# A change to a kernel

A Trainium2 kernel in raw Bass. Each change is traced through the code before it is run; then its result is given, and at the end why.

## The inputs

From the reference program:

~~~python
kernel_name = 'mk_gnn_ffn_d4_gnn_r16_9f5d5f'
~~~

The reference program's inputs, by name, type and shape:

~~~text
x: float32 [625, 768]
src: int32 [10000]
dst: int32 [10000]
edge_type_3: int32 [10000]
node_type_3: int32 [625]
L0_gnn_t: float32 []
L0_gnn_W1: float32 [768, 1536]
L0_gnn_b1: float32 [1536]
L0_gnn_bn_gamma: float32 [1536]
L0_gnn_bn_beta: float32 [1536]
L0_gnn_bn_mean: float32 [1536]
L0_gnn_bn_var: float32 [1536]
L0_gnn_W2: float32 [1536, 768]
L0_gnn_b2: float32 [768]
L0_ffn_gate_w: float32 [8, 768]
L0_ffn_w1: float32 [8, 768, 192]
L0_ffn_b1: float32 [8, 192]
L0_ffn_w2: float32 [8, 192, 768]
L0_ffn_b2: float32 [8, 768]
L1_gnn_W1: float32 [768, 768]
L1_gnn_b1: float32 [768]
L1_gnn_W2: float32 [768, 768]
L1_gnn_b2: float32 [768]
L1_ffn_router_w: float32 [8, 768]
L1_ffn_w1: float32 [8, 128, 768]
L1_ffn_w2: float32 [8, 768, 128]
L2_gnn_W1: float32 [1024, 768]
L2_gnn_att_src1: float32 [8, 128]
L2_gnn_att_dst1: float32 [8, 128]
L2_gnn_b1: float32 [1024]
L2_gnn_W2: float32 [768, 1024]
L2_gnn_att_src2: float32 [1, 768]
L2_gnn_att_dst2: float32 [1, 768]
L2_gnn_b2: float32 [768]
L2_ffn_slot_params: float32 [768, 8, 4]
L2_ffn_scale: float32 []
L2_ffn_W_down: float32 [8, 768, 96]
L2_ffn_b_down: float32 [8, 96]
L2_ffn_W_up: float32 [8, 96, 768]
L2_ffn_b_up: float32 [8, 768]
L3_gnn_node_emb: float32 [3, 128]
L3_gnn_w_rel1: float32 [3, 896, 896]
L3_gnn_w_root1: float32 [896, 896]
L3_gnn_b1: float32 [896]
L3_gnn_w_rel2: float32 [3, 896, 768]
L3_gnn_w_root2: float32 [896, 768]
L3_gnn_b2: float32 [768]
L3_gnn_w_rel3: float32 [3, 768, 768]
L3_gnn_w_root3: float32 [768, 768]
L3_gnn_b3: float32 [768]
L3_ffn_gate_w: float32 [8, 768]
L3_ffn_w1: float32 [8, 768, 192]
L3_ffn_b1: float32 [8, 192]
L3_ffn_w2: float32 [8, 192, 768]
L3_ffn_b2: float32 [8, 768]
~~~

## The kernel

This version passes the check below. Parts that the changes do not touch are left out, as marked.

~~~python
import numpy as np
import concourse.bass as bass
import concourse.mybir as mybir
from concourse.alu_op_type import AluOpType as ALU
from contextlib import ExitStack
f32, f32r = mybir.dt.float32, mybir.dt.float32r
bf16, i16, i32, u32 = mybir.dt.bfloat16, mybir.dt.int16, mybir.dt.int32, mybir.dt.uint32
ACT = mybir.ActivationFunctionType
AX = mybir.AxisListType
P = 128
NODES, D = 625, 768
NT, TN = 5, 125
NP = NODES + 1
CH = [(0, 314), (314, 312)]
KD = D // P
EDGES = 10000
ET = EDGES // TN
HALF = NP // 2
FRACTION = 2.0 ** -12
SPAN = 16
SPANS = ET // SPAN
assert SPAN * SPANS == ET and SPAN * TN < 2048
ROUNDER = 1.5 * 2.0 ** 23
TYPE_DIM = 128
D1 = D + TYPE_DIM
K1 = D1 // P
RELS = 3
EXPERTS = 8
HEADS, HEAD_DIM = 8, 128
SLOTS = 32
# ... lines 31 to 37 stand in the diff
UP_UNITS = dict(g0=12, f0=12, f1=8, f3=12)
# ... lines 39 to 53 left out
FIRST_UNIT, at = {}, 0
for kind, key in SEQ_A + SEQ_B + SEQ_C:
# ... lines 56 to 60 left out
COLS, at = {}, 0
# ... lines 62 to 67 left out
def plan_groups():
    groups = []
    where = {}
    def add(label, idx, sem, value):
        where[label, idx] = len(groups)
        groups.append((sem, value))
    def several(label, n, sem, first=0, per=1):
# ... lines 75 to 95 left out
    def rows(c):
        for i in range(2):
            add("g2p_asT", 2 * c + i, "g2p_asT_read", 2 * c + i + 1)
        for i in range(4):
# ... lines 100 to 115 stand in the diff
    several("g0_xT", 2 * NT, "g0_xT_copied")
# ... lines 117 to 139 left out
    attention_groups("g2p", HEADS)
# ... lines 141 to 157 left out
    for key, k in (("g3a", K1), ("g3b", K1), ("g3c", KD)):
# ... lines 159 to 168 left out
def families():
    table = {}
    def family(kind, totals):
        base = 0
        for layer, total in totals:
            table[layer + "_" + kind] = (kind, base)
            base += total
    def each(layers, total):
        return [(s, total) for s in layers.split()]
# ... lines 178 to 181 left out
        for layer in "f0_x f1_x g2_x f2_x g3a_h g3b_h g3c_h f3_x".split():
# ... lines 183 to 186 left out
    family("T_pad", each("g0_x f0_x f1_x g2_x f2_x g3a_h g3b_h g3c_h f3_x", 2))
    for layer in "g0_x f0_x f1_x g2_x f2_x g3a_h g3b_h g3c_h f3_x".split():
# ... lines 189 to 195 stand in the diff
    family("bias_full", [("g0", 16), ("f0", 64), ("g1", 16), ("g1b", 16), ("g2", 16), ("f2", 16), ("g3a", 16),
                         ("g3b", 16), ("g3c", 16), ("f3", 64)])
# ... lines 198 to 201 left out
    for kind in ("rounded", "whole", "counted"):
        family(kind, each("A R0 R1", SPANS * NT))
    family("whole_added", each("A R0 R1", (SPANS - 1) * NT))
# ... lines 205 to 211 stand in the diff
        family(kind, [("g2p", n * HEADS), ("g2q", n)])
    family("asT_read", [("g2p", 8), ("g2q", 2)])
# ... lines 214 to 217 left out
def network(nc, x_in, edges_in, wa, wb, wc, cols_in, bias_in, rows_in, att_in, scalars_in, w_down_in,
            w_up_in, emb_in, types_in, out):
    ctx = ExitStack()
    with ctx:
        sems = {}
        def S(event):
            name = FAMILY.get(event, (event, 0))[0]
            if name not in sems:
                sems[name] = ctx.enter_context(nc.semaphore(name))
            return sems[name]
        def E(event, count):
            return S(event), count + FAMILY.get(event, (event, 0))[1]
# ... lines 230 to 241 left out
        def at_(name, shape, dt, off):
            return nc.alloc_sbuf_tensor_at(name, shape, dt, offset=off)
# ... lines 244 to 246 left out
        XT = region(2 * up32(K1 * NP * 4) + 64)
        HT = region(2 * 12 * NP * 4)
        NM = region(2 * NT * D1 * 4)
        xt_lo_off = XT + up32(K1 * NP * 4)
# ... lines 251 to 253 left out
        nm_hi = at_("nm_hi", [TN, NT, D1], f32r, NM)
        nm_lo = at_("nm_lo", [TN, NT, D1], f32r, NM + NT * D1 * 4)
        xn = at_("xn", [TN, NT, D], f32, HT)
        e_hi = at_("e_hi", [TN, NT, D], f32r, HT + 15360)
        e_lo = at_("e_lo", [TN, NT, D], f32r, HT + 30720)
        acc = at_("acc", [TN, NT, D1], f32, HT)
        rel = at_("rel", [TN, RELS, NT, NP], f32r, HT + 17920)
# ... lines 261 to 267 left out
        HD = HEAD_DIM + 2
        h1 = at_("h1", [TN, NT, HEADS, HD], f32, NM)
# ... lines 270 to 273 left out
        prob = [at_(f"prob{i}", [TN, NT, NP], f32, XT + i * up32(NT * NP * 4)) for i in range(2)]
        uB = [at_(f"uB{i}", [TN, 2, NP], f32, XT + 2 * up32(NT * NP * 4) + i * up32(2 * NP * 4)) for i in range(2)]
# ... lines 276 to 278 left out
        sp_hi = at_("sp_hi", [P, KD, SLOTS], f32r, XT + up32(KD * NP * 4))
        sp_lo = at_("sp_lo", [P, KD, SLOTS], f32r, xt_lo_off + up32(KD * NP * 4))
        adj = new("adj", [TN, NT, NP], f32r)
# ... lines 282 to 311 left out
        sp_tmp = at_("sp_tmp", [P, KD, SLOTS], f32, tmp_off)
        used_small = [0]
        def sm(n):
            a = used_small[0]
            used_small[0] += n
            assert used_small[0] <= SMALL
            return small[:, a:a + n]
        stats, moments, rstd = sm(NT * 12), sm(NT * 2), sm(NT)
        t_col, slot_scale, tiny, rounder, unrounder = (sm(1) for _ in range(5))
        dinv, rel_inv = sm(NT), sm(RELS * NT)
        peak, peak_all = sm(8), sm(2)
        bn_s, bn_b = sm(12), sm(12)
        iota8, rel_index = sm(8), sm(1)
        logit8, prob8, hot8, top8, idx8f = (sm(NT * 8) for _ in range(5))
# ... lines 326 to 332 stand in the diff
        asT = at_("asT", [2, NP], f32, gat_small)
        uT = at_("uT", [HEADS, NP], f32, gat_small + up32(NP * 4))
        vT = at_("vT", [HEADS, NP], f32, gat_small + 2 * up32(NP * 4))
        assert gat_small + 3 * up32(NP * 4) <= NM + 2 * NT * D1 * 4
        head_sel = at_("head_sel", [HEADS, HEADS, P], f32, ht_lo_off + 8 * NP * 4)
        uv = at_("uv", [TN, 2, NT, 8], f32, ht_lo_off + 8 * NP * 4 + 4096)
        asB = at_("asB", [TN, 2, NP], f32, tmp_off)
        mean = at_("mean", [TN, 2, NT, HEAD_DIM], f32, tmp_off)
# ... lines 341 to 347 left out
        def f2_new(name, shape):
            off = f2s[0]
            f2s[0] += up32(int(np.prod(shape[1:])) * 4)
            assert f2s[0] <= NM + 2 * NT * D1 * 4
            return at_(name, shape, f32, off)
# ... lines 353 to 355 left out
        logitsT, combineT = f2_new("logitsT", [SLOTS, NP]), f2_new("combineT", [SLOTS, NP])
        tildeT = f2_new("tildeT", [P, KD, SLOTS])
# ... lines 358 to 370 stand in the diff
        whole_parts = {"A": at_("whole_parts_A", [TN, NT, HALF], f32, HT + 52224),
                       "R": at_("whole_parts_R", [TN, NT, HALF], f32, xt_lo_off)}
# ... lines 373 to 377 left out
        def bank(label, i):
            return banks[WHERE[label, i] % 8]
        def col(name, i=None):
            a, b = COLS[name]
            return cols[:, a:b] if i is None else cols[:, a + i:a + i + 1]
        def await_group(engine, label, i):
            engine.wait_ge(*E("group_closed", WHERE[label, i] + 1))
        def f(ap):
            return ap.bitcast(f32)
# ... lines 387 to 501 left out
        def _(act):
            done = [0]
            def link(ins):
                done[0] += 1
                ins.then_inc(S("act_step"), 1)
                act.wait_ge(*E("act_step", done[0]))
# ... lines 508 to 514 left out
            def root_of_variance(s):
                act.wait_ge(*E(s + "_var", 1))
                act.activation(rstd[0:TN], rstd[0:TN], ACT.Sqrt).then_inc(S(s + "_std"), 1)
            def xT_high(label, k):
                for i in range(2 * NT):
                    n, (a, b) = i // 2, ((0, 4), (4, k))[i % 2]
                    await_group(act, label, i)
# ... lines 522 to 530 stand in the diff
                    ft, (c0, cn) = i // 2, CH[i % 2]
# ... lines 532 to 573 left out
            def expert_layer(s, tiles, func, biased):
                root_of_variance(s)
                xT_high(s + "_xT", KD)
                for c, (c0, cn) in enumerate(CH):
                    await_group(act, s + "_routerT", c)
                    act.activation(router_T[:, c0:c0 + cn], bank(s + "_routerT", c)[0:EXPERTS, 0:cn], ACT.Copy
                                   ).then_inc(S(s + "_routerT_read"), 1)
                act.wait_ge(*E(s + "_shifted", 1))
                act.activation(prob8[0:TN], prob8[0:TN], ACT.Exp).then_inc(S(s + "_exp"), 1)
                hidden(s, tiles, func, (lambda m: dict(bias=col(s + "_b1", m))) if biased else (lambda m: {}),
                       s + "_weighted")
# ... lines 585 to 617 left out
            for i in range(2 * NT):
                n, (a, b) = i // 2, ((0, 4), (4, KD))[i % 2]
                await_group(act, "g0_xT", i)
                act.activation(xT_full[:, a:b, n * TN:(n + 1) * TN],
                               bank("g0_xT", i)[:, 0:(b - a) * TN].rearrange("p (k n) -> p k n", n=TN),
                               ACT.Copy).then_inc(S("g0_xT_copied"), 1)
# ... lines 624 to 637 left out
            act.activation(dinv[0:TN], dinv[0:TN], ACT.Sqrt).then_inc(S("g1_dinv"), 1)
# ... lines 639 to 642 left out
            expert_layer("f0", 12, ACT.Gelu, True)
# ... lines 644 to 650 stand in the diff
            for i in range(2 * NT):
# ... lines 652 to 671 left out
            def attention(layer, heads):
                act.wait_ge(*E(layer + "_max_done", NT * heads))
                def head_out(h):
                    for i, (a, b) in enumerate(((0, 4), (4, NT))):
# ... lines 676 to 678 left out
                        act.activation(head_T[:, a * TN:b * TN], bank("g2p_outT", 2 * h + i)[:, 0:(b - a) * TN],
# ... lines 680 to 702 stand in the diff
            act.wait_ge(*E("g2p_scores", 8 * 2 * NT))
            act.dma_start(att[:, :, 0:D], att_in[2:4, 0:D].unsqueeze(0).to_broadcast([TN, 2, D])
                          ).then_inc(S("g2q_att_full"), 16)
            for i in range(2 * NT):
                n, c = i % NT, i // NT
                await_group(act, "g2b", i)
                act.activation(h2[:, n, c * 384:(c + 1) * 384], bank("g2b", i)[0:TN, 0:384], ACT.Copy
# ... lines 710 to 719 stand in the diff
            xT_high("f2_xT", KD)
# ... lines 721 to 731 left out
            fill_bias("g3a_bias_full", 4, D1)
# ... lines 733 to 746 stand in the diff
                    act.wait_ge(*E("g3a_acc", 2 * NT))
# ... lines 748 to 755 left out
        def _(dve):
            done = [0]
            def link(ins):
                done[0] += 1
                ins.then_inc(S("dve_step"), 1)
                dve.wait_ge(*E("dve_step", done[0]))
# ... lines 762 to 768 stand in the diff
                            last = node_stats(n, c)
                    link(last)
                for n in range(NT):
                    last = dve.bn_aggr(moments[0:TN, 2 * n:2 * n + 2], stats[0:TN, 12 * n:12 * n + 12])
                link(last)
                TS(rstd[0:TN], moments[0:TN].rearrange("p (n k) -> p n k", k=2)[:, :, 1], LN_EPS, None, ALU.add
# ... lines 775 to 780 stand in the diff
            def add_bias(s, n_cols=D):
# ... lines 782 to 788 left out
            def xT_low_half(label, k):
                clear_pad(label + "_pad")
                for i in range(2 * NT):
# ... lines 792 to 794 left out
                    TT(xT_lo[:, a:b, at], bank(label, i)[:, 0:(b - a) * TN].rearrange("p (k n) -> p k n", n=TN),
                       f(xT_hi[:, a:b, at]), ALU.subtract).then_inc(S(label + "_low"), 1)
            def nodes_low(width, src, high, low):
                for n in range(NT):
# ... lines 799 to 805 stand in the diff
                TT(dst_place[:], dst_place[:], edge[:, 1], ALU.add).then_inc(S("dst_split"), 1)
                TS(dst_adds[:], dst_adds[:], FRACTION - 1.0, 1.0, ALU.mult, ALU.add).then_inc(S("dst_split"), 1)
                dve.wait_ge(*E("dst_split", 3 * (sweeps[0][0] != "A") + 3))
                def hot(label, source, t, k):
                    TS(src_hot[:, k], iota[:, 0:NODES], source[:, bass.ds(t, 1)], None, ALU.is_equal
                       ).then_inc(S(label + "_hot"), 1)
                    TS(dst_hot[:, k], iota[:, 0:HALF + 1], dst_place[:, bass.ds(t, 1)], dst_adds[:, bass.ds(t, 1)],
                       ALU.is_equal, ALU.mult).then_inc(S(label + "_hot"), 1)
                def settle(label, target, span):
                    for s in range(NT):
                        i = span * NT + s
                        dve.wait_ge(*E(label + "_rounded", i + 1))
                        if span and (i >= NT + 4 or label == "R1"):
                            dve.wait_ge(*E(label + "_fraction_added", max(0, min(i - NT - 3, (SPANS - 2) * NT))))
                            if i - 4 >= (SPANS - 1) * NT:
                                dve.wait_ge(*E(label + "_fraction_summed", i - 3 - (SPANS - 1) * NT))
                        dst = fraction_parts[:, i % 4] if span else target[:, s, HALF:NP]
                        STT(dst, rounded[:, i % 2], -ROUNDER, bank(label, i)[0:TN, 0:HALF],
                            ALU.add, ALU.subtract).then_inc(S(label + "_counted"), 1)
# ... lines 825 to 829 left out
                for n, (label, source, target, span) in enumerate(spans):
                    first, used = span * SPAN, span * (SPAN - 1)
                    for t in range(OSLOTS):
                        if n:
                            before, last = spans[n - 1][0], spans[n - 1][3]
                            if t < OSLOTS - 1:
                                dve.wait_ge(*E(before + "_hot_used", last * (SPAN - 1) + SPAN - OSLOTS + t + 1))
                            else:
                                await_group(dve, before, last * NT + NT - 1)
                        hot(label, source, first + t, t)
# ... lines 840 to 845 stand in the diff
                            hot(label, source, q * OSLOTS + (first + k), k)
# ... lines 847 to 854 left out
            def add_to_nodes(s, label, factor=None, between=None):
                for i in range(2 * NT):
# ... lines 857 to 861 left out
                    else:
                        STT(x[:, n, at], bank(label, i)[0:TN, 0:384], factor[0:TN, n:n + 1], x[:, n, at],
                            ALU.mult, ALU.add).then_inc(S(s + "_x"), 1)
# ... lines 865 to 952 left out
            def expert_layer(s, tiles, measured=True):
                layer_norm(s, lambda n: xn[:, n], measured)
                dve.memset(cpad[:], 0.0).then_inc(S(s + "_cpad_clear"), 1)
                dve.memset(f(cT_hi[:, NODES:NP]), 0.0).then_inc(S(s + "_cT_pad"), 1)
                dve.memset(f(cT_lo[:, NODES:NP]), 0.0).then_inc(S(s + "_cT_pad"), 1)
                xT_low_half(s + "_xT", KD)
                route(s)
                hidden_low(s, tiles, True)
                add_to_nodes(s, s + "_down")
# ... lines 962 to 1007 left out
            for j in range(2 * KD + 1):
                if j < 2 * KD:
                    (c0, cn), ft = CH[j % 2], j // 2
                    at, T, R = slice(c0, c0 + cn), tmp[:, j % 2, 0:cn], tmp[:, 2 + j % 2, 0:cn]
                    dve.wait_ge(*E("g0_den_read", j + 1))
                    link(dve.reciprocal(R, R))
                    TT(T, bank("g0_num", j)[:, 0:cn], R, ALU.mult).then_inc(S("g0_num_read"), 1)
# ... lines 1015 to 1026 left out
            dve.reciprocal(dinv[0:TN], dinv[0:TN]).then_inc(S("g1_deg_ready"), 1)
            for s in range(NT):
                at = slice(s * TN, (s + 1) * TN)
                TT(adj[:, s, at], f(adj[:, s, at]), ident[0:TN, 0:TN], ALU.add).then_inc(S("self_loops"), 1)
            dve.wait_ge(*E("g0_residual", 2 * NT))
            dve.memset(bias8[:], 0.0).then_inc(S("f0_rows_clear"), 1)
# ... lines 1033 to 1043 stand in the diff
            messages_low("g1a", "g1a_agg", KD)
            dve.wait_ge(*E("g1b_bias_full", 16))
            for i in range(2 * NT + 1):
                if i < 2 * NT:
# ... lines 1048 to 1050 left out
                    STT(xn[:, n, at], bank("g1a", i)[0:TN, 0:384], dinv[0:TN, n:n + 1], bias[:, at],
                        ALU.mult, ALU.add).then_inc(S("g1a_read"), 1)
# ... lines 1053 to 1055 left out
                if i >= 1:
# ... lines 1057 to 1059 left out
                    TT(nm_lo[:, n, at], xn[:, n, at], f(nm_hi[:, n, at]), ALU.subtract).then_inc(S("g1b_nodes_low"), 1)
            messages_low("g1b", "g1b_agg", KD)
            await_group(dve, "g1b_agg", 2 * KD - 1)
            for s in range(NT):
                at = slice(s * TN, (s + 1) * TN)
                TT(adj[:, s, at], f(adj[:, s, at]), ident[0:TN, 0:TN], ALU.subtract).then_inc(S("no_self_loops"), 1)
# ... lines 1066 to 1075 left out
            dve.tensor_copy(head_sel[:], ident[0:8, 0:8].unsqueeze(2).to_broadcast([8, 8, P])).then_inc(S("head_sel"), 1)
# ... lines 1077 to 1118 left out
            def attention(layer, heads):
                dve.memset(uT[:, NODES:NP], 0.0).then_inc(S(layer + "_pads"), 1)
                dve.memset(vT[:, NODES:NP], 0.0).then_inc(S(layer + "_pads"), 1)
                TS(a_src5[0:TN], a_src[0:TN], 0.2, None, ALU.mult)
                dve.wait_ge(*E(layer + "_max_done", NT * heads))
# ... lines 1124 to 1130 left out
                for i in range(4):
                    dst, (a, b) = (uT, vT)[i // 2], ((0, 4), (4, NT))[i % 2]
                    await_group(dve, layer + "_uvT", i)
# ... lines 1134 to 1172 stand in the diff
            link(dve.memset(a_dst[0:TN], 0.0))
# ... lines 1174 to 1190 left out
            dve.wait_ge(*E("g2q_scores", 2))
# ... lines 1192 to 1197 stand in the diff
                    if i % 2 == 0:
                        link(TS(sum8[0:TN, n:n + 1], bank("g2q_agg", i)[0:TN, 384:385], 1e-16, None, ALU.add))
# ... lines 1200 to 1225 stand in the diff
                    dve.wait_ge(*E("f2_squared", n))
                dve.tensor_tensor_reduce(f2_junk[:], xn[:, n], xn[:, n], 1.0, 0.0, ALU.mult, ALU.add,
# ... lines 1228 to 1231 left out
            for n in range(NT):
                TS(xn[:, n], xn[:, n], sum8[0:TN, n:n + 1], None, ALU.mult).then_inc(S("f2_unit"), 1)
            for i in range(2 * NT):
# ... lines 1235 to 1237 left out
                TT(xT_lo[:, a:b, at], bank("f2_xT", i)[:, 0:(b - a) * TN].rearrange("p (k n) -> p k n", n=TN),
                   f(xT_hi[:, a:b, at]), ALU.subtract).then_inc(S("f2_xT_low"), 1)
# ... lines 1240 to 1283 left out
            TS(type_hot[:], node_type_i[:], rel_index[0:RELS], None, ALU.is_equal).then_inc(S("type_hot"), 1)
            for n in range(NT):
                await_group(dve, "g3_emb", n)
                dve.tensor_copy(acc[:, n, D:D1], bank("g3_emb", n)[0:TN, 0:TYPE_DIM]).then_inc(S("g3_emb_low"), 1)
# ... lines 1288 to 1292 left out
            for r in range(RELS - 1):
                last = TT(rel_source[:, r], rel_source[:, r], src_plus[:], ALU.mult)
            link(last)
# ... lines 1296 to 1313 stand in the diff
                    at = slice(n * TN, (n + 1) * TN)
# ... lines 1315 to 1320 stand in the diff
                    at = slice(c * width, (c + 1) * width)
                    await_group(dve, key + "_root", i)
                    TT(acc[:, n, at], bank(key + "_root", i)[0:TN, 0:width], bias[:, at], ALU.add
                       ).then_inc(S(key + "_acc"), 1)
                for r in range(RELS):
# ... lines 1326 to 1333 left out
                    dve.wait_ge(*E(key + "_acc", 2 * NT * (r + 1)))
                    for i in range(2 * NT):
                        n, c = i % NT, i // NT
                        at = slice(c * width, (c + 1) * width)
                        await_group(dve, f"{key}_rel{r}", i)
# ... lines 1339 to 1357 stand in the diff
                g = WHERE[label, i]
                if g >= 8:
                    pe.wait_ge(*E(*GROUPS[g - 8]))
                return banks[g % 8]
            closed = [0]
            def close(ins, label, i):
                assert WHERE[label, i] == closed[0], (label, i)
                closed[0] += 1
                ins.then_inc(S("group_closed"), 1)
            def three(dst, l_hi, l_lo, r_hi, r_lo, start, stop):
# ... lines 1368 to 1378 stand in the diff
                                            ident[0:TN, 0:TN])
                    close(last, label, i)
# ... lines 1381 to 1461 left out
            def expert_layer(s, tiles, gate):
# ... lines 1463 to 1580 left out
            pe.wait_ge(*E("head_sel", 1))
# ... lines 1582 to 1589 left out
            def attention(layer, heads, product):
                pe.wait_ge(*E(layer + "_uv", 2))
                for i in range(4):
# ... lines 1593 to 1595 left out
                        last = pe.transpose(dst[0:8, (n - a) * TN:(n - a + 1) * TN], uv[:, i // 2, n], ident[0:TN, 0:TN])
# ... lines 1597 to 1624 stand in the diff
                    close(last, "g2p_outT", 2 * h + i)
# ... lines 1626 to 1642 left out
            pe.wait_ge(*E("slots_split", 1))
# ... lines 1644 to 1703 left out
            for n in range(NT):
                dst = open_bank("g3_emb", n)
                close(pe.matmul(dst[0:TN, 0:TYPE_DIM], type_hot[:, n * TN:(n + 1) * TN], emb[:], start=True, stop=True),
                      "g3_emb", n)
# ... lines 1708 to 1714 stand in the diff
                pe.wait_ge(*E(key + "_nodes_low", NT))
                for r in range(RELS):
                    if key == "g3a":
                        if r == 0:
                            pe.wait_ge(*E("last_relation", NT))
# ... lines 1720 to 1748 left out
    for key, n in feeds.items():
# ... lines 1750 to 1791 left out
~~~

## The check

Each version is built for the chip and then run in the instruction-level simulator with its race detector on. The run must end, and the outputs must be finite and agree with the reference within bounds. A version can fail by a data race, a semaphore race, a deadlock, NaN or inf, wrong values, a read of memory that it has not written, or a refusal by the build. The simulator fills memory that was never written with NaN and refuses most reads of bytes that still belong to an earlier tile.

## Change 1, to the kernel above

~~~diff
--- before.py
+++ after.py
@@ -31,7 +31,7 @@
 SLOT_H = 96
 UNIT, UNIT_WIDE = 768, 896
 RING = 3
-SMALL = 592
+SMALL = 608
 EXPERT_LAG = 5
 LN_EPS = 1e-5
 FAR = -2.0 ** 100
@@ -100,16 +100,19 @@
             add("g2p_asB", 4 * c + i, "g2p_asB_read", 4 * c + i + 1)
     def attention_groups(layer, heads):
         several(layer + "_uvT", 4, layer + "_uvT_read")
+        def broadcast(h):
+            for i in range(4):
+                add(layer + "_uvB", 4 * h + i, layer + "_uvB_read", 4 * h + i + 1)
+        broadcast(0)
         for h in range(heads + 2):
-            if h < heads:
-                for i in range(4):
-                    add(layer + "_uvB", 4 * h + i, layer + "_uvB_read", 4 * h + i + 1)
+            if layer == "g2p" and 1 <= h <= heads:
+                for i in range(2):
+                    add("g2p_agg", 2 * (h - 1) + i, "g2p_mean", 2 * (h - 1) + i + 1)
+            if h + 1 < heads:
+                broadcast(h + 1)
             if layer == "g2p" and h >= 2:
                 for i in range(2):
                     add("g2p_outT", 2 * (h - 2) + i, "g2p_relu", 2 * (h - 2) + i + 1)
-            if layer == "g2p" and 1 <= h <= heads:
-                for n in range(NT):
-                    add("g2p_agg", NT * (h - 1) + n, "g2p_mean", NT * (h - 1) + n + 1)
     add("g0_maxT", 0, "g0_max_read", 1)
     add("g0_maxB", 0, "g0_maxB_read", 1)
     sweep("A")
@@ -189,7 +192,7 @@
         table[layer + "T_pad"] = table.pop(layer + "_T_pad")
     family("activated", [("g0", 24), ("f0", 24), ("f1", 16), ("f3", 24)])
     family("weighted", [("f0", 24), ("f1", 16), ("f3", 24)])
-    family("x", each("g0 f0 g1 f1 g2 f2", 2 * NT) + [("g3", NT), ("f3", 2 * NT)])
+    family("x", each("g0 f0 g1 f1 g2 f2 g3 f3", 2 * NT))
     for kind, n in (("routed", 1), ("routerT_read", 2), ("shifted", 1), ("exp", 1), ("probs", 1), ("combine", 1), ("cT_pad", 2), ("cT_high", NT),
                     ("combineT", NT), ("cpad_clear", 1)):
         family(kind, each("f0 f1 f3", n))
@@ -205,7 +208,7 @@
     family("fraction_added", each("A R0 R1", (SPANS - 2) * NT))
     family("fraction_summed", each("A R0 R1", NT))
     family("counts_ready", each("A R0 R1", NT))
-    family("nodes", each("g3b g3c", NT))
+    family("nodes", each("g3b g3c", 2 * NT))
     family("acc", each("g3a g3b g3c", 2 * NT * FEEDS))
     for kind, n in (("asB_read", 2), ("max_done", NT), ("uvB_read", 4), ("shift", NT), ("leaky", NT), ("powers", 1),
                     ("prob", 1)):
@@ -326,7 +329,7 @@
         sum8, run8 = sm(NT), sm(8)
         sel8 = sm(SLOTS)
         a_src, a_dst, a_src5, a_max = (sm(NT * 8) for _ in range(4))
-        no_edge = sm(NT)
+        no_edge, slot_sum = sm(NT), sm(KD * 4)
         a_part = sm(NT * 4)
         idx8 = new("idx8", [P, NT * 8], u32)
         emb = at_("emb", [RELS, TYPE_DIM], f32, tmp_off + 3200)
@@ -358,13 +361,13 @@
         slot_hidden = f2_new("slot_hidden", [SLOT_H, EXPERTS, 4])
         hidden_diag = f2_new("hidden_diag", [SLOT_H, EXPERTS * 36])
         slot_out = f2_new("slot_out", [SLOTS, D])
-        slot_sum, col_peak, col_sum = f2_new("slot_sum", [P, KD * 4]), f2_new("col_peak", [TN, NT]), f2_new("col_sum", [TN, NT])
+        col_peak, col_sum = f2_new("col_peak", [TN, NT]), f2_new("col_sum", [TN, NT])
         row_peak, row_sum = f2_new("row_peak", [SLOTS, 1]), f2_new("row_sum", [SLOTS, 1])
         f2_junk = f2_new("f2_junk", [TN, D])
         node_type_i = at_("node_type_i", [RELS, NODES], i32, tmp_off)
-        types = at_("types", [TN, ET], f32, NM)
-        src_plus = at_("src_plus", [TN, ET], f32, NM + 320)
-        rel_source = at_("rel_source", [TN, RELS - 1, ET], f32, NM + 640)
+        types = at_("types", [TN, ET], f32, xt_lo_off + 6400)
+        src_plus = at_("src_plus", [TN, ET], f32, xt_lo_off + 6400 + 320)
+        rel_source = at_("rel_source", [TN, RELS - 1, ET], f32, xt_lo_off + 6400 + 640)
         rounded = at_("rounded", [TN, 2, HALF], f32, tmp_off)
         fraction_parts = at_("fraction_parts", [TN, 4, HALF], f32, tmp_off + up32(2 * HALF * 4))
         assert up32(2 * HALF * 4) + 4 * HALF * 4 <= TSLOTS * CH[0][1] * 4
@@ -522,9 +525,9 @@
                     act.activation(xT_hi[:, a:b, n * TN:(n + 1) * TN],
                                    bank(label, i)[:, 0:(b - a) * TN].rearrange("p (k n) -> p k n", n=TN),
                                    ACT.Copy).then_inc(S(label + "_high"), 1)
-            def nodes_high(full, width, src, high):
+            def nodes_high(full, width, src, high, before=0):
                 for n in range(NT):
-                    act.wait_ge(*E(full, n + 1))
+                    act.wait_ge(*E(full, before + n + 1))
                     act.activation(nm_hi[:, n, 0:width], src[:, n, 0:width], ACT.Copy).then_inc(S(high), 1)
             def messages_high(key, label, k, first=0):
                 for i in range(2 * k):
@@ -644,7 +647,7 @@
             act.wait_ge(*E("f0_x", 2 * NT))
             fill_bias("g1_bias_full", 2, D)
             root_of_variance("g1")
-            nodes_high("g1_scaled_nodes", D, xn, "g1_nodes_high")
+            nodes_high("g1_xn", D, xn, "g1_nodes_high")
             act.wait_ge(*E("g1_bias_used", 1))
             fill_bias("g1b_bias_full", 1, D)
             messages_high("g1a", "g1a_agg", KD)
@@ -680,23 +683,26 @@
                                        ACT.Relu, bias=col("g2_b1", h)).then_inc(S("g2p_relu"), 1)
                     act.wait_ge(*E("g2p_relu", 2 * h + 2))
                     act.activation(hT_hi[:, h, 0:NODES], head_T[:], ACT.Copy).then_inc(S("g2p_high"), 1)
+                def logit_parts(h):
+                    for i in range(4):
+                        c0, cn = CH[i % 2]
+                        await_group(act, layer + "_uvB", 4 * h + i)
+                        act.activation(uB[h % 2][:, i // 2, c0:c0 + cn], bank(layer + "_uvB", 4 * h + i)[0:TN, 0:cn],
+                                       ACT.Copy).then_inc(S(layer + "_uvB_read"), 1)
+                logit_parts(0)
                 for h in range(heads + 2):
-                    if h < heads:
-                        for i in range(4):
-                            c0, cn = CH[i % 2]
-                            await_group(act, layer + "_uvB", 4 * h + i)
-                            act.activation(uB[h % 2][:, i // 2, c0:c0 + cn], bank(layer + "_uvB", 4 * h + i)[0:TN, 0:cn],
-                                           ACT.Copy).then_inc(S(layer + "_uvB_read"), 1)
                     if 1 <= h <= heads:
                         act.wait_ge(*E(layer + "_leaky", NT * h))
                         act.activation(prob[(h - 1) % 2][:], prob[(h - 1) % 2][:], ACT.Exp).then_inc(S(layer + "_powers"), 1)
                     if h < heads:
                         act.wait_ge(*E(layer + "_uvB_read", 4 * h + 4))
                         if h >= 2:
-                            await_group(act, "g2p_agg", NT * (h - 2) + NT - 1)
+                            await_group(act, "g2p_agg", 2 * (h - 2) + 1)
                         for s in range(NT):
                             act.activation(prob[h % 2][:, s], uB[h % 2][:, 0], ACT.Identity,
                                            bias=a_src[0:TN, 8 * s + h:8 * s + h + 1]).then_inc(S(layer + "_shift"), 1)
+                    if h + 1 < heads:
+                        logit_parts(h + 1)
                     if layer == "g2p" and h >= 2:
                         head_out(h - 2)
             attention("g2p", HEADS)
@@ -710,10 +716,10 @@
                                ).then_inc(S("g2_h2"), 1)
             rows_broadcast("g2q", 0, 1)
             attention("g2q", 1)
+            act.wait_ge(*E("slots_squared", 1))
+            act.activation(slot_sum, slot_sum, ACT.Sqrt).then_inc(S("slots_norm"), 1)
             act.wait_ge(*E("g2_bias_used", 1))
             act.dma_start(bias8[0:8, :], rows_in[8:16, :]).then_inc(S("f2_bias_full"), 16)
-            act.wait_ge(*E("slots_squared", 1))
-            act.activation(slot_sum[:], slot_sum[:], ACT.Sqrt).then_inc(S("slots_norm"), 1)
             root_of_variance("f2")
             act.wait_ge(*E("f2_squared", NT))
             act.activation(sum8[0:TN], sum8[0:TN], ACT.Sqrt).then_inc(S("f2_norm"), 1)
@@ -733,14 +739,16 @@
             act.dma_start(node_type_i[:], types_in.to_broadcast([RELS, NODES])).then_inc(S("types_loaded"), 16)
             act.dma_start(emb[:], emb_in).then_inc(S("emb_loaded"), 16)
             root_of_variance("g3")
+            nodes_high("g3_emb_low", D1, acc, "g3a_nodes_high")
             for r in range(RELS - 1):
                 for span in range(SPANS):
                     counts(f"R{r}", rel[:, r], span)
                 second_half(f"R{r}", rel[:, r])
             for key, k, full, prev in (("g3a", K1, "g3_emb_low", None), ("g3b", K1, "g3b_nodes", "g3a"),
                                        ("g3c", KD, "g3c_nodes", "g3b")):
-                nodes_high(full, k * P, acc, key + "_nodes_high")
                 xT_high(key + "_hT", k)
+                if key != "g3a":
+                    nodes_high(full, k * P, acc, key + "_nodes_high", NT)
                 for r in range(RELS):
                     messages_high(key, f"{key}_agg{r}", k)
                 if key == "g3a":
@@ -762,7 +770,7 @@
             TT, TS, STT = dve.tensor_tensor, dve.tensor_scalar, dve.scalar_tensor_tensor
             def node_stats(n, c):
                 return dve.bn_stats(stats[0:TN, 12 * n + 6 * c:12 * n + 6 * c + 6], x[:, n, c * 384:(c + 1) * 384])
-            def layer_norm(s, dst, measured=False):
+            def layer_norm(s, dst, measured=False, factor=None):
                 if not measured:
                     for n in range(NT):
                         for c in range(2):
@@ -775,6 +783,8 @@
                    ).then_inc(S(s + "_var"), 1)
                 dve.wait_ge(*E(s + "_std", 1))
                 link(dve.reciprocal(rstd[0:TN], rstd[0:TN]))
+                if factor is not None:
+                    link(TT(rstd[0:TN], rstd[0:TN], factor[0:TN], ALU.mult))
                 for n in range(NT):
                     TS(dst(n), x[:, n], moments[0:TN, 2 * n:2 * n + 1], rstd[0:TN, n:n + 1], ALU.subtract, ALU.mult
                        ).then_inc(S(s + "_xn"), 1)
@@ -799,7 +809,7 @@
                     dve.wait_ge(*E(high, n + 1))
                     TT(nm_lo[:, n, 0:width], src[:, n, 0:width], f(nm_hi[:, n, 0:width]), ALU.subtract
                        ).then_inc(S(low), 1)
-            def one_hots(sweeps):
+            def one_hots(sweeps, behind=None):
                 link(TS(dst_adds[:], edge[:, 1], float(HALF), None, ALU.is_ge))
                 TS(dst_place[:], dst_adds[:], -float(HALF), None, ALU.mult).then_inc(S("dst_split"), 1)
                 dve.wait_ge(*E("dst_split", 3 * (sweeps[0][0] != "A") + 1))
@@ -840,6 +850,8 @@
                     if n:
                         before, _, its_target, last = spans[n - 1]
                         settle(before, its_target, last)
+                        if behind:
+                            behind(n)
                     with dve.Fori(1, SPAN // OSLOTS) as q:
                         for k in range(OSLOTS):
                             dve.wait_ge(*E(label + "_hot_used", q * OSLOTS + (k - OSLOTS + 1 + used)))
@@ -1033,11 +1045,8 @@
             hidden_low("g0", 12, False)
             add_to_nodes("g0", "g0d")
             expert_layer("f0", 12)
-            layer_norm("g1", lambda n: xn[:, n], True)
             dve.wait_ge(*E("g1_dinv", 1))
-            for n in range(NT):
-                dve.wait_ge(*E("g1_xn", n + 1))
-                TS(xn[:, n], xn[:, n], dinv[0:TN, n:n + 1], None, ALU.mult).then_inc(S("g1_scaled_nodes"), 1)
+            layer_norm("g1", lambda n: xn[:, n], True, dinv)
             nodes_low(D, xn, "g1_nodes_high", "g1_nodes_low")
             dve.wait_ge(*E("g1_bias_full", 16))
             add_bias("g1")
@@ -1134,39 +1143,42 @@
                     dve.tensor_copy(dst[:, a * TN:b * TN], bank(layer + "_uvT", i)[0:8, 0:(b - a) * TN]
                                     ).then_inc(S(layer + "_uvT_read"), 1)
                 def head_mean(h):
+                    parts = ((0, 3), (3, NT))
                     total = prob8[0:TN, NT * h:NT * h + NT]
-                    for n in range(NT):
-                        i = NT * h + n
-                        await_group(dve, "g2p_agg", i)
-                        TS(total[:, n:n + 1], bank("g2p_agg", i)[0:TN, HEAD_DIM:HEAD_DIM + 1], 1e-16, None, ALU.add
-                           ).then_inc(S("g2p_sum"), 1)
-                    dve.wait_ge(*E("g2p_sum", NT * (h + 1)))
+                    def sums(i):
+                        a, b = parts[i]
+                        return bank("g2p_agg", 2 * h + i)[0:TN, 0:(b - a) * (HEAD_DIM + 1)].rearrange(
+                            "p (n d) -> p n d", d=HEAD_DIM + 1)
+                    for i, (a, b) in enumerate(parts):
+                        await_group(dve, "g2p_agg", 2 * h + i)
+                        TS(total[:, a:b], sums(i)[:, :, HEAD_DIM], 1e-16, None, ALU.add).then_inc(S("g2p_sum"), 1)
+                    dve.wait_ge(*E("g2p_sum", 2 * h + 2))
                     link(dve.reciprocal(total, total))
                     if h >= 2:
                         await_group(dve, "g2p_outT", 2 * (h - 2) + 1)
-                    for n in range(NT):
-                        i = NT * h + n
-                        TS(mean[:, h % 2, n], bank("g2p_agg", i)[0:TN, 0:HEAD_DIM], total[:, n:n + 1], None, ALU.mult
+                    for i, (a, b) in enumerate(parts):
+                        TT(mean[:, h % 2, a:b], sums(i)[:, :, 0:HEAD_DIM],
+                           total[:, a:b].unsqueeze(2).to_broadcast([TN, b - a, HEAD_DIM]), ALU.mult
                            ).then_inc(S("g2p_mean"), 1)
                 def head_low(h):
                     dve.wait_ge(*E("g2p_high", h + 1))
                     TT(hT_lo[:, h, 0:NODES], head_T[:], f(hT_hi[:, h, 0:NODES]), ALU.subtract).then_inc(S("g2p_low"), 1)
-                for h in range(heads + 2):
+                for h in range(heads + 3):
                     if 1 <= h <= heads:
                         pr = prob[(h - 1) % 2]
                         dve.wait_ge(*E(layer + "_powers", h))
                         STT(pr[:].rearrange("p n j -> p (n j)"), pr[:].rearrange("p n j -> p (n j)"), 3.0,
                             f(adj[:]).rearrange("p n j -> p (n j)"), ALU.min, ALU.mult).then_inc(S(layer + "_prob"), 1)
+                    if layer == "g2p" and 2 <= h < heads + 2:
+                        head_mean(h - 2)
+                    if layer == "g2p" and h >= 3:
+                        head_low(h - 3)
                     if h < heads:
                         pr = prob[h % 2]
                         for s in range(NT):
                             dve.wait_ge(*E(layer + "_shift", NT * h + s + 1))
                             STT(pr[:, s], uB[h % 2][:, 1], a_src5[0:TN, 8 * s + h:8 * s + h + 1], pr[:, s],
                                 ALU.add, ALU.max).then_inc(S(layer + "_leaky"), 1)
-                    if layer == "g2p" and 1 <= h <= heads:
-                        head_mean(h - 1)
-                    if layer == "g2p" and h >= 2:
-                        head_low(h - 2)
             attention("g2p", HEADS)
             dve.wait_ge(*E("g2q_att_full", 16))
             dve.memset(a_src[0:TN], 0.0)
@@ -1192,6 +1204,23 @@
             read_source_rows("g2q", 0)
             greatest_scores("g2q", 0)
             attention("g2q", 1)
+            def kp(t):
+                return t.rearrange("d (k p) -> d k p", k=KD)
+            slots = col("slots").rearrange("d (k n p) -> d k n p", k=KD, n=EXPERTS)
+            link(TT(sp_tmp[:], col("slots").rearrange("d (k s) -> d k s", k=KD),
+                    col("slots").rearrange("d (k s) -> d k s", k=KD), ALU.mult))
+            dve.tensor_reduce(kp(slot_sum), sp_tmp[:].rearrange("d k (n p) -> d k p n", n=EXPERTS), AX.X, ALU.add
+                              ).then_inc(S("slots_squared"), 1)
+            dve.wait_ge(*E("slots_norm", 1))
+            link(TS(slot_sum, slot_sum, 1e-6, None, ALU.add))
+            link(dve.reciprocal(slot_sum, slot_sum))
+            for n in range(EXPERTS):
+                last = TT(sp_tmp[:].rearrange("d k (n p) -> d k n p", n=EXPERTS)[:, :, n], slots[:, :, n],
+                          kp(slot_sum), ALU.mult)
+            link(last)
+            link(TS(sp_tmp[:], sp_tmp[:], slot_scale, None, ALU.mult))
+            link(dve.tensor_copy(sp_hi[:], sp_tmp[:]))
+            TT(sp_lo[:], sp_tmp[:], f(sp_hi[:]), ALU.subtract).then_inc(S("slots_split"), 1)
             for n in range(NT):
                 for i, at, cn in ((2 * n, slice(384, D), 384), (2 * n + 1, slice(0, 384), 384)):
                     await_group(dve, "g2q_agg", i)
@@ -1200,26 +1229,12 @@
                         link(dve.reciprocal(sum8[0:TN, n:n + 1], sum8[0:TN, n:n + 1]))
                     STT(x[:, n, at], bank("g2q_agg", i)[0:TN, 0:cn], sum8[0:TN, n:n + 1], x[:, n, at],
                         ALU.mult, ALU.add).then_inc(S("g2_x"), 1)
-            dve.wait_ge(*E("g2_x", 2 * NT))
-            def kp(t):
-                return t.rearrange("d (k p) -> d k p", k=KD)
-            slots = col("slots").rearrange("d (k n p) -> d k n p", k=KD, n=EXPERTS)
-            link(TT(sp_tmp[:], col("slots").rearrange("d (k s) -> d k s", k=KD),
-                    col("slots").rearrange("d (k s) -> d k s", k=KD), ALU.mult))
-            dve.tensor_reduce(kp(slot_sum[:]), sp_tmp[:].rearrange("d k (n p) -> d k p n", n=EXPERTS), AX.X, ALU.add
-                              ).then_inc(S("slots_squared"), 1)
-            dve.wait_ge(*E("slots_norm", 1))
-            link(TS(slot_sum[:], slot_sum[:], 1e-6, None, ALU.add))
-            link(dve.reciprocal(slot_sum[:], slot_sum[:]))
-            for n in range(EXPERTS):
-                last = TT(sp_tmp[:].rearrange("d k (n p) -> d k n p", n=EXPERTS)[:, :, n], slots[:, :, n],
-                          kp(slot_sum[:]), ALU.mult)
+                dve.wait_ge(*E("g2_x", 2 * n + 2))
+                node_stats(n, 0)
+                last = node_stats(n, 1)
             link(last)
-            link(TS(sp_tmp[:], sp_tmp[:], slot_scale, None, ALU.mult))
-            link(dve.tensor_copy(sp_hi[:], sp_tmp[:]))
-            TT(sp_lo[:], sp_tmp[:], f(sp_hi[:]), ALU.subtract).then_inc(S("slots_split"), 1)
             clear_pad("f2_xT_pad")
-            layer_norm("f2", lambda n: xn[:, n])
+            layer_norm("f2", lambda n: xn[:, n], True)
             dve.wait_ge(*E("f2_xn", NT))
             for n in range(NT):
                 if n:
@@ -1296,18 +1311,14 @@
             for r in range(RELS - 1):
                 last = TS(rel_source[:, r], rel_source[:, r], -1.0, None, ALU.add)
             link(last)
-            one_hots([(f"R{r}", rel_source[:, r], rel[:, r]) for r in range(RELS - 1)])
-            for s in range(NT):
-                dve.wait_ge(*E("R0_whole_added", (SPANS - 1) * NT))
-                dve.wait_ge(*E("R0_counts_ready", NT))
-                TT(rel[:, 2, s], f(adj[:, s]), f(rel[:, 0, s]), ALU.subtract).then_inc(S("others"), 1)
-            for s in range(NT):
-                dve.wait_ge(*E("R1_whole_added", (SPANS - 1) * NT))
-                dve.wait_ge(*E("R1_counts_ready", s + 1))
-                dve.wait_ge(*E("others", s + 1))
-                TT(rel[:, 2, s], f(rel[:, 2, s]), f(rel[:, 1, s]), ALU.subtract).then_inc(S("last_relation"), 1)
-            nodes_low(D1, acc, "g3a_nodes_high", "g3a_nodes_low")
+            def low_nodes(n):
+                if n <= NT:
+                    dve.wait_ge(*E("g3a_nodes_high", n))
+                    TT(nm_lo[:, n - 1], acc[:, n - 1], f(nm_hi[:, n - 1]), ALU.subtract).then_inc(S("g3a_nodes_low"), 1)
+            one_hots([(f"R{r}", rel_source[:, r], rel[:, r]) for r in range(RELS - 1)], low_nodes)
             for key, k, width in (("g3a", K1, 448), ("g3b", K1, 384), ("g3c", KD, 384)):
+                if key == "g3a":
+                    dve.wait_ge(*E("R1_whole_added", (SPANS - 1) * NT))
                 clear_pad(key + "_hT_pad")
                 for i in range(2 * NT):
                     n, (a, b) = i // 2, ((0, 4), (4, k))[i % 2]
@@ -1315,6 +1326,19 @@
                     dve.wait_ge(*E(key + "_hT_high", i + 1))
                     TT(xT_lo[:, a:b, at], bank(key + "_hT", i)[:, 0:(b - a) * TN].rearrange("p (k n) -> p k n", n=TN),
                        f(xT_hi[:, a:b, at]), ALU.subtract).then_inc(S(key + "_hT_low"), 1)
+                if key == "g3a":
+                    for s in range(NT):
+                        dve.wait_ge(*E("R0_whole_added", (SPANS - 1) * NT))
+                        dve.wait_ge(*E("R0_counts_ready", NT))
+                        TT(rel[:, 2, s], f(adj[:, s]), f(rel[:, 0, s]), ALU.subtract).then_inc(S("others"), 1)
+                    for s in range(NT):
+                        dve.wait_ge(*E("R1_whole_added", (SPANS - 1) * NT))
+                        dve.wait_ge(*E("R1_counts_ready", s + 1))
+                        dve.wait_ge(*E("others", s + 1))
+                        TT(rel[:, 2, s], f(rel[:, 2, s]), f(rel[:, 1, s]), ALU.subtract).then_inc(S("last_relation"), 1)
+                else:
+                    nodes_low(k * P, acc, key + "_nodes_high", key + "_nodes_low")
+                dve.wait_ge(*E(key + "_nodes_low", NT))
                 dve.wait_ge(*E(key + "_bias_full", 16))
                 for i in range(2 * NT):
                     n, c = i % NT, i // NT
@@ -1339,19 +1363,20 @@
                         STT(acc[:, n, at], bank(f"{key}_rel{r}", i)[0:TN, 0:width],
                             rel_inv[0:TN, r * NT + n:r * NT + n + 1], acc[:, n, at], ALU.mult, ALU.add
                             ).then_inc(S(key + "_acc"), 1)
-                dve.wait_ge(*E(key + "_acc", 2 * NT * (RELS + 1)))
-                if key != "g3c":
-                    out_key, out_k = ("g3b", K1) if key == "g3a" else ("g3c", KD)
-                    for n in range(NT):
-                        TS(acc[:, n, 0:2 * width], acc[:, n, 0:2 * width], 0.0, None, ALU.max
-                           ).then_inc(S(out_key + "_nodes"), 1)
-                    nodes_low(2 * width, acc, out_key + "_nodes_high", out_key + "_nodes_low")
-                else:
-                    for n in range(NT):
-                        STT(x[:, n], acc[:, n, 0:D], 0.0, x[:, n], ALU.max, ALU.add).then_inc(S("g3_x"), 1)
-                    dve.wait_ge(*E("g3_x", NT))
+                        if r == RELS - 1:
+                            dve.wait_ge(*E(key + "_acc", 2 * NT * (r + 1) + i + 1))
+                            if key != "g3c":
+                                TS(acc[:, n, at], acc[:, n, at], 0.0, None, ALU.max
+                                   ).then_inc(S({"g3a": "g3b", "g3b": "g3c"}[key] + "_nodes"), 1)
+                            else:
+                                STT(x[:, n, at], acc[:, n, at], 0.0, x[:, n, at], ALU.max, ALU.add
+                                    ).then_inc(S("g3_x"), 1)
+                                dve.wait_ge(*E("g3_x", i + 1))
+                                last = node_stats(n, c)
+                                if i == 2 * NT - 1:
+                                    link(last)
             dve.memset(bias8[:], 0.0).then_inc(S("f3_rows_clear"), 1)
-            expert_layer("f3", 12, False)
+            expert_layer("f3", 12)
         @block.tensor
         def _(pe):
             def open_bank(label, i):
@@ -1368,11 +1393,11 @@
                 pe.matmul(dst, l_hi, r_hi, start=start, stop=False)
                 pe.matmul(dst, l_hi, r_lo, start=False, stop=False)
                 return pe.matmul(dst, l_lo, r_hi, start=False, stop=stop)
-            def transposes(label, src, k, ready):
+            def transposes(label, src, k, ready, before=0):
                 for i in range(2 * NT):
                     n, (a, b) = i // 2, ((0, 4), (4, k))[i % 2]
                     if i % 2 == 0:
-                        pe.wait_ge(*E(ready, n + 1))
+                        pe.wait_ge(*E(ready, before + n + 1))
                     dst = open_bank(label, i)
                     for j in range(a, b):
                         last = pe.transpose(dst[:, (j - a) * TN:(j - a + 1) * TN], src[:, n, j * P:(j + 1) * P],
@@ -1597,28 +1622,33 @@
                     close(last, layer + "_uvT", i)
                 pe.wait_ge(*E(layer + "_pads", 2))
                 pe.wait_ge(*E(layer + "_uvT_read", 4))
+                def broadcast(h):
+                    for i in range(4):
+                        c0, cn = CH[i % 2]
+                        dst = open_bank(layer + "_uvB", 4 * h + i)
+                        close(pe.matmul(dst[0:TN, 0:cn], head_sel[:, h, 0:TN], (uT, vT)[i // 2][:, c0:c0 + cn],
+                                        start=True, stop=True), layer + "_uvB", 4 * h + i)
+                broadcast(0)
                 for h in range(heads + 2):
-                    if h < heads:
-                        for i in range(4):
-                            c0, cn = CH[i % 2]
-                            dst = open_bank(layer + "_uvB", 4 * h + i)
-                            close(pe.matmul(dst[0:TN, 0:cn], head_sel[:, h, 0:TN], (uT, vT)[i // 2][:, c0:c0 + cn],
-                                            start=True, stop=True), layer + "_uvB", 4 * h + i)
+                    if 1 <= h <= heads:
+                        product(h - 1)
+                    if h + 1 < heads:
+                        broadcast(h + 1)
                     if heads > 1 and h >= 2:
                         turn_head(h - 2)
-                    if 1 <= h <= heads:
-                        product(h - 1)
             def head_product(h):
                 pe.wait_ge(*E("g2p_prob", h + 1))
-                for n in range(NT):
-                    dst = open_bank("g2p_agg", NT * h + n)
-                    for s in range(NT):
-                        last = pe.matmul(dst[0:TN, 0:HEAD_DIM + 1], prob[h % 2][:, s, n * TN:(n + 1) * TN],
-                                         h1[:, s, h, 0:HEAD_DIM + 1], start=s == 0, stop=s == NT - 1)
-                    close(last, "g2p_agg", NT * h + n)
+                for i, (a, b) in enumerate(((0, 3), (3, NT))):
+                    dst = open_bank("g2p_agg", 2 * h + i)
+                    for n in range(a, b):
+                        at = (n - a) * (HEAD_DIM + 1)
+                        for s in range(NT):
+                            last = pe.matmul(dst[0:TN, at:at + HEAD_DIM + 1], prob[h % 2][:, s, n * TN:(n + 1) * TN],
+                                             h1[:, s, h, 0:HEAD_DIM + 1], start=s == 0, stop=s == NT - 1)
+                    close(last, "g2p_agg", 2 * h + i)
             def turn_head(h):
                 for i, (a, b) in enumerate(((0, 4), (4, NT))):
-                    pe.wait_ge(*E("g2p_mean", NT * h + b))
+                    pe.wait_ge(*E("g2p_mean", 2 * h + 2))
                     dst = open_bank("g2p_outT", 2 * h + i)
                     for n in range(a, b):
                         last = pe.transpose(dst[:, (n - a) * TN:(n - a + 1) * TN], mean[:, h % 2, n], ident[0:TN, 0:TN])
@@ -1708,7 +1738,7 @@
             for r in range(RELS - 1):
                 count_edges(f"R{r}")
             for key, k, ready in (("g3a", K1, "g3_emb_low"), ("g3b", K1, "g3b_nodes"), ("g3c", KD, "g3c_nodes")):
-                transposes(key + "_hT", acc, k, ready)
+                transposes(key + "_hT", acc, k, ready, 0 if key == "g3a" else NT)
                 pe.wait_ge(*E(key + "_hT_pad", 2))
                 pe.wait_ge(*E(key + "_hT_low", 2 * NT))
                 down(key, key + "_root", xT_hi, xT_lo, lambda k: None)
~~~

### Trace

1. Hunks in order.
- SMALL 592→608.
- `attention_groups`: PSUM group order; `g2p_agg` goes from 5 groups a head to 2.
- `family("x")`: g3 gets 10. `family("nodes")`: 10 each.
- `slot_sum` moves from the NM region into `small`; `types`, `src_plus`, `rel_source` move from NM to `xt_lo_off + 6400`.
- `nodes_high` gets `before`; g1 uses `g1_xn`.
- ACT attention: `logit_parts` one head ahead.
- ACT: slot norm placed before the bias DMA; `nodes_high` of g3a placed before the counts, those of g3b/g3c after `xT_high`.
- DVE: `layer_norm` factor, `behind` in `one_hots`, g1 scaling folded in, `head_mean` in two parts and reordered, slots block before the g2 residual, f2 statistics in that loop.
- DVE g3: low nodes during counting, `last_relation` later, relu/residual per half, f3 statistics early.
- PE: `transposes` gets `before`; attention reordered; three or two products per bank.

2. Small columns. 60+10+5+5+5+15+8+2+12+12+8+1 = 143; five of 40 give 343; `sum8, run8` 13 →356; `sel8` 32 →388; four of 40 →548; `no_edge` 5, `slot_sum` 24, `a_part` 20 →597. 597 ≤ 608, so the assert holds. `small` grows by 64 bytes a partition.

3. Group order. Plan: uvT, uvB0, then per h: agg(h-1), uvB(h+1), outT(h-2). PE: `broadcast(0)`, then `product(h - 1)`, `broadcast(h + 1)`, `turn_head(h - 2)`. At h=0 only uvB1; at h=4 agg3, uvB5, outT2; at h=8 agg7, outT6; at h=9 outT7. They agree, so `assert WHERE[label, i] == closed[0]` holds. For g2q, heads=1: uvB0, then product.

4. Does the new order deadlock? Relative group numbers: uvT 0-3, uvB0 4-7, uvB1 8-11, agg0 12-13, uvB2 14-17, agg1 18-19, uvB3 20-23, outT0 24-25, agg2 26-27, uvB4 28-31. uvB3 (20, 21) waits for agg0's means 1 and 2; agg2 (26) waits for agg1's mean. DVE at h=2 does prob(1), then mean(0), then leaky(2). prob(1) needs `powers` 2, from ACT h=2 after `leaky` 10, made at DVE h=1. At DVE h=3: prob(2), mean(1), then head_low(0), which needs `g2p_high` 1 from ACT h=2. ACT h=2 runs shift(2), logit_parts(3), head_out(0); logit_parts(3) needs PE h=2 `broadcast(3)`, after product(1), and mean(0). Nothing there needs DVE beyond h=2. product(2) at PE h=3 needs prob 3 and mean 3, both reached at DVE h=3 before `head_low`. In the tail, agg7 waits for uvB7's reads and outT7 for agg6's means, both earlier. `range(heads + 3)` lets DVE h=10 do head_low(7). No cycle.

5. Is `uB` overwritten early? `logit_parts(h + 1)` writes `uB[(h+1)%2]`, last used by head h-1. At iteration h≥1 ACT has waited `leaky` for NT*h, which covers head h-1 and, through it, ACT's own shift reads. For h=0 it is the first use of `uB[1]`, in the same XT buffer as `uB[0]`. Ordered.

6. `prob` reuse: shift(h) awaits agg `2 * (h - 2) + 1`, the last of that head's two groups. Correct constant. `mean[:, h % 2]` reuse awaits outT 2(h-2)+1; both transposes wait `2 * h + 2` means. `g2p_sum` waits 2h+2 of two increments a head. Consistent.

7. PSUM packing. Three products take 3*129=387 ≤512 fp32 columns in one bank. Could a later `start` destroy an earlier part? The Trainium skill's PSUM page states that `first_mm` clears bits of the bank, not data, and harms only a group still open. Each n runs all five s before the next n starts, so none is open. DVE reads after `group_closed`, which is attached to the last matmul. The new TT has one PSUM input and one SBUF broadcast, which is within the page's limit of one PSUM tensor input.

8. The slots block now runs while PE may compute g2q products. `sp_hi` is at XT+15040..15808, inside `prob[1]` (12544..25064). `sp_lo` is at XT+17536+15040=32576..33344, inside `uB[1]` (30112..35120). g2q has one head, so only `prob[0]` (to 12520) and `uB[0]` (25088..30096) are live. Head 7 of g2p used the odd buffers; `head_mean(7)` awaited its product, and its leaky step preceded `powers` 8, which DVE awaited. `sp_tmp` at `tmp_off` shares bytes with `asB` and `mean`: `max_done` and `g2p_high` 8 close those. The live g2q operands in XT stay clear of these bytes; the placement of `h2` is left out, but prob and uB fill XT (35136 bytes).

9. `slot_sum` is fully written by `tensor_reduce` before ACT's `Sqrt`; ACT waits `slots_squared`, DVE `slots_norm`. ACT after attention depends on nothing that DVE does after that wait. No cycle. Bank reuse of `g2q_agg` 8 and 9 waits on DVE reads that follow; fine.

10. f2 statistics: per n, `g2_x` ≥ 2n+2, then two `node_stats`; `link(last)` precedes `bn_aggr` under `measured=True`. All 60 columns are written.

11. g1: `dinv` is awaited through `g1_dinv`, an ACT step well before `f0`. `link(reciprocal)` and `link(TT)` order `rstd` before use. The product is mathematically the old one. `g1_xn` rises five times.

12. `types` spans xt_lo 6400..7680, above `whole_parts` R (5*313*4=6260) and below `sp_lo`'s 15040. The lines that fill it are left out; the old place held NM bytes needed in f2, and the new bytes' f2 user seen is `xT_lo`. The printed lines show no conflict. Does g3a's `xT_lo` clobber them? DVE waits `R1_whole_added` 20 before `clear_pad`; that count follows the last hot and the last read of the parts. Closed.

13. ACT writes `nm_hi` before counting, each tile after `g3_emb_low` n+1. That lies after f2's residual. Where `type_hot` sits is left out; nothing printed puts it in NM. `low_nodes` runs for n=1..9, acting for 1..5, each awaiting `g3a_nodes_high` n. ACT's waits there need only emb, which PE makes before counting. So 5 `g3a_nodes_low` arrive.

14. g3 order: PE transposes; ACT `xT_high` then `nodes_high`; DVE `hT_low` then `nodes_low`; PE root, then `nodes_low`. For g3a `last_relation` comes before DVE's root evacuation and PE awaits it after root. No cycle. `acc` is overwritten only after `nodes_low` NT and the root group, so every reader is done.

15. Halves: i=c*5+n, `acc` wait 30+i+1, reaching 40. `nodes` tile n is complete at 5+n+1, as `before=NT` asks. `g3_x` reaches 10, matching the family, so f3's base is right. Statistics for f3 follow each `g3_x` wait; all ten are written, and the last is linked.

16. No fault found. The riskiest new access is the write of `sp_hi`/`sp_lo` under running g2q products; it closes by one head using `prob[0]` and `uB[0]` only. Remaining doubt sits in left-out lines: the filling of `types`, `type_hot`, and any unseen wait on an old count. The forecast is a pass.

Verdict before the run: it passes the check (chance of passing: 82 in 100).

### Result

The version passed the check.

## Why change 1 passed

A near version failed with a data race:

~~~text
RaceCondition: Single-core race (core 0)
WRITE(xT_lo_51) without proper synchronization with prior op READ(whole_parts_R_138) which is Pool instruction #340, but this WRITE is only synchronized with Pool instructions through #338.
Prior Instruction I-703 :  PL TensorTensor wait:S[whole_added]>=52 out=[dt.float32r@rel_60_set+3756:[[9390, 125], [1, 313]]] in=[dt.float32@rel_60_set+3756:[[9390, 125], [1, 313]], dt.float32@whole_parts_R_138_set+313:[[1565, 125], [1, 313]]] op=AluOpType.add  update:S[whole_added]++1
Current Instruction I-6182 : DVE Memset out=[dt.float32@xT_lo_51_set+625:[[4382, 128], [626, 7]]] mode=Const constant=0  update:S[T_pad]++1
~~~

From that version to this one:

~~~diff
--- before.py
+++ after.py
@@ -1318,4 +1318,6 @@
             one_hots([(f"R{r}", rel_source[:, r], rel[:, r]) for r in range(RELS - 1)], low_nodes)
             for key, k, width in (("g3a", K1, 448), ("g3b", K1, 384), ("g3c", KD, 384)):
+                if key == "g3a":
+                    dve.wait_ge(*E("R1_whole_added", (SPANS - 1) * NT))
                 clear_pad(key + "_hT_pad")
                 for i in range(2 * NT):
@@ -1337,4 +1339,5 @@
                 else:
                     nodes_low(k * P, acc, key + "_nodes_high", key + "_nodes_low")
+                dve.wait_ge(*E(key + "_nodes_low", NT))
                 dve.wait_ge(*E(key + "_bias_full", 16))
                 for i in range(2 * NT):
~~~

The change moves the `last_relation` block behind the g3a transposes. That block held `dve.wait_ge(*E("R1_whole_added", (SPANS - 1) * NT))`, which had stood before `clear_pad` and protected the passing kernel. This version puts the same wait directly before `clear_pad(key + "_hT_pad")` for g3a.

The near version lacks it. Its message names the DVE memset of `xT_lo` against the Pool read of `whole_parts_R`; the DVE is ordered only through Pool #338, the read is #340. The bytes coincide: `whole_parts["R"]` sits at `xt_lo_off`, the pad starts at element 625, and the read covers 313 to 625. Output offset 3756 = 3130 + 626 is `rel[:, 1, 1]`, hence sweep R1. R1's base in `whole_added` is 40, so the restored wait asks for 60, a count reached only when all 20 R1 adds are done.

The rule comes from the message: a write needs a wait that covers the earlier read by another engine. The Trainium skill also says that engines synchronize only through semaphores.

The near version also lacks `dve.wait_ge(*E(key + "_nodes_low", NT))`. Whether that omission alone fails is not run.

On a chip. No chip run of this version is shown, and a pass in the simulator leaves that open.

The trace in hindsight. The forecast was right. Step 12 decided it: it asked whether g3a's `xT_lo` overwrites the moved tables and closed that, with the last read of the parts, on the restored `R1_whole_added` wait, the line whose absence made the near version race. Step 14 also relied on the other wait that the near version lacks, `nodes_low` NT. The 597 columns, the group order, the XT offsets, and the counts 40 and 10 recount correctly. Two sentences are worded wrongly, without effect on the verdict. In step 9 ACT after attention does depend on later DVE work, since `root_of_variance("f2")` waits `f2_var`; what rules out the cycle is that ACT's `Sqrt` of `slot_sum` comes directly after attention and waits only `slots_squared`. In step 12 6400..7680 is the span of `types`, `src_plus` and `rel_source` together; `types` alone ends at 6720. Steps 8, 12 and 13 rested partly on left-out lines, namely the place of `h2`, the filling of `types`, the Pool adds and `type_hot`; the pass settles these for the simulator only. Step 16 named the slot splits as riskiest, while the near run points to the `xT_lo` pad.

To carry over. When a block is moved later, list the waits inside it and check whether writes that now precede it relied on them, above all writes to a buffer sharing bytes with one that another engine still reads.
